# A change to a kernel

A Trainium2 kernel in raw Bass. Each change is traced through the code before it is run; then its result is given, and at the end why.

## The inputs

From the reference program:

~~~python
kernel_name = 'mk_gnn_preln_d4_gnn_r16_a83d61'
~~~

The reference program's inputs, by name, type and shape:

~~~text
x: float32 [3125, 128]
src: int32 [50000]
dst: int32 [50000]
edge_weight: float32 [50000]
L0_gnn_W0: float32 [128, 64]
L0_gnn_b0: float32 [64]
L0_gnn_W1: float32 [128, 64]
L0_gnn_b1: float32 [64]
L0_gnn_fc0: float32 [64, 1]
L0_gnn_bf0: float32 [1]
L0_gnn_fc1: float32 [64, 1]
L0_gnn_bf1: float32 [1]
L1_gnn_W_lin: float32 [128, 128]
L1_gnn_b_lin: float32 [128]
L1_gnn_W_att: float32 [256, 4]
L1_gnn_b_att: float32 [4]
L2_gnn_Wq1: float32 [128, 512]
L2_gnn_bq1: float32 [512]
L2_gnn_Wk1: float32 [128, 512]
L2_gnn_bk1: float32 [512]
L2_gnn_Wv1: float32 [128, 512]
L2_gnn_bv1: float32 [512]
L2_gnn_Ws1: float32 [128, 512]
L2_gnn_bs1: float32 [512]
L2_gnn_Wq2: float32 [512, 256]
L2_gnn_bq2: float32 [256]
L2_gnn_Wk2: float32 [512, 256]
L2_gnn_bk2: float32 [256]
L2_gnn_Wv2: float32 [512, 256]
L2_gnn_bv2: float32 [256]
L2_gnn_Ws2: float32 [512, 128]
L2_gnn_bs2: float32 [128]
L3_gnn_ln_gamma: float32 [128]
L3_gnn_ln_beta: float32 [128]
L3_gnn_W: float32 [128, 256]
L3_gnn_b: float32 [128]
~~~

## The kernel

This version passes the check below. Parts that the changes do not touch are left out, as marked.

~~~python
import concourse.bass as bass
from concourse import mybir
from contextlib import ExitStack
class Steps:
    def __init__(self, eng, sem, i, per, first=0):
        self.eng, self.sem, self.start, self.per, self.n = eng, sem, i * per + first, per, 0
    def did(self, ins):
        self.n += 1
        ins.then_inc(self.sem, 1)
    def link(self, ins):
        self.did(ins)
        self.eng.wait_ge(self.sem, self.start + self.n)
    def end(self):
        assert self.n == self.per, (self.n, self.per)
def gnn_stack(nc, a, out):
    f32, bf16, i32 = mybir.dt.float32, mybir.dt.bfloat16, mybir.dt.int32
    ALU, ACT, AX = mybir.AluOpType, mybir.ActivationFunctionType, mybir.AxisListType.X
    ds = bass.ds
    x_in, src_in, dst_in, w_in = a["x"], a["src"], a["dst"], a["edge_weight"]
    P, F = 128, 128
    N, E = x_in.shape[0], src_in.shape[0]
    NB = -(-N // P)
    NFULL = N // P
    NREST = N - NFULL * P
    NP = NB * P
    J = 400
    HU = 8
# ... lines 28 to 30 left out
    QU = 4
    S4 = 4
    U = S4 * HU
    G = -(-(E // P + NB) // U)
    T = G * U
    TQ = T // 4
# ... lines 37 to 40 left out
    BIG = float(2.0 ** 120)
# ... lines 42 to 47 stand in the diff
        def sb(name, shape, dt=f32):
            return ctx.enter_context(nc.sbuf_tensor(name, shape, dt))
        def sem(name):
            return ctx.enter_context(nc.semaphore(name))
        def dram(name, shape, dt=f32):
            return nc.dram_tensor(name, shape, dt, kind="Internal").ap()
        RW = (3, 2)
# ... lines 55 to 65 left out
        rows_h2 = dram("rows_of_h2_by_position", [P, T * F])
        rows_v2 = dram("rows_of_v2_by_position", [P, T * 256])
        x = sb("x_nodes", [P, NB, F])
        acc = sb("acc", [P, NB, 512])
        big = sb("big", [P, NB, 512])
        h2T = sb("h2T", [P, NP])
        rec = [sb("rec_s", [P, T, RW[0]]), sb("rec_d", [P, T, RW[1]])]
        blk = [sb("block_of_tile_s", [P, T], i32), sb("block_of_tile_d", [P, T], i32)]
        alpha = sb("alpha", [P, T, 4])
        ident = sb("ident", [P, P])
        iota_f = sb("iota_f", [P, P])
# ... lines 77 to 81 left out
        def view(base, at, shape, dt=f32):
            n = 1
            for s in shape:
                n *= s
            words = n if dt in (f32, i32) else n // 2
            v = base[:, at:at + words]
            if dt != f32:
                v = v.bitcast(dt)
            if len(shape) == 2:
                v = v.rearrange("p (a b) -> p a b", a=shape[0])
            if len(shape) == 3:
                v = v.rearrange("p (a b c) -> p a b c", a=shape[0], b=shape[1])
            return v
        def carve(at, shape, dt=f32):
            return view(work, at, shape, dt)
        accf = acc[:, :, :].rearrange("p a b -> p (a b)")
        bigf = big[:, :, :].rearrange("p a b -> p (a b)")
        ring = carve(0, [U, F])
        ring140 = carve(0, [U, 140])
# ... lines 101 to 114 stand in the diff
        ohTr = carve(0, [2, HU * P], bf16)
# ... lines 116 to 120 left out
        relw = sb("relw", [P, 2, HU, 5])
# ... lines 122 to 173 left out
        XR = 4 * P
        MASKS = 3076
        def masks(n):
            base, at = (accf, 0) if n < 2 else (bigf, 3 * NP)
# ... lines 178 to 180 left out
        pw = view(accf, 5124, [4, XR])
        run = view(accf, 7172, [4, XR])
        keyR = accf[:, 9220:9220 + XR]
        keyS = accf[:, 9732:9732 + T]
# ... lines 185 to 197 left out
        ps = ctx.enter_context(nc.psum_tensor("ps", [P, 8, 512], f32))
# ... lines 199 to 202 left out
        node1 = sb("node1", [P, NB, 16])
# ... lines 204 to 209 stand in the diff
        zE = sb("zE", [P, 2, HU, 4])
        aS = sb("aS", [P, 2 * HU, 4])
        xl = bigf[:, 0:NP].rearrange("p (b f) -> p b f", f=F)
        q2 = bigf[:, 0:2 * NP].rearrange("p (b f) -> p b f", f=256)
        s2 = bigf[:, 2 * NP:3 * NP].rearrange("p (b f) -> p b f", f=F)
        kv = [bigf[:, at:at + CB * 512].rearrange("p (b f) -> p b f", f=512) for at in (3 * NP, 2 * NP)]
        hT_all = accf[:, NP:2 * NP]
        wlinT = carve(5120, [P])
# ... lines 218 to 223 stand in the diff
        bv_part = carve(6528, [512], bf16)
# ... lines 225 to 260 left out
        s_gate = sem("gate")
# ... lines 262 to 266 left out
        s_rows = [sem(f"rows_moved{k}") for k in range(S4)]
# ... lines 268 to 276 left out
        block = ctx.enter_context(nc.Block())
# ... lines 278 to 286 left out
        def ph(name):
            if name not in made:
                made[name] = sem(name)
            return made[name]
        rounds = {n: r for r, n in enumerate(("L0h1", "L0h2", "L1C", "L2A", "L2D", "L3"))}
# ... lines 292 to 298 stand in the diff
        BANKS = [range(b, min(b + 4, NB)) for b in range(0, NB, 4)]
# ... lines 300 to 310 left out
        ROOTD = float(F) ** -0.5
        SORTED = {"keys_ready": 1, "degrees": 2, "bases": 3, "ends": 4}
# ... lines 313 to 320 stand in the diff
            return EARLIER.get(name, 0) * G * S4 + half_no(i, h)
# ... lines 322 to 328 left out
        def copied(i, h):
# ... lines 330 to 337 stand in the diff
            return ring512[h // 2][:, (h % 2) * HU:(h % 2 + 1) * HU, :]
        def rel_count(name, i, h):
            return (rel_rounds[name] * G * 2 + i * 2 + h // 2 + 1) * 16
        def loaded_blocks(engine, o, i, h):
            return [b for c in (0, QU) for b in nc.values_load_multi_w_load_instructions(
                blk[o][0:1, ds(i * U + h * HU + c, QU)], engines=[engine], min_val=0, max_val=NB - 1,
                skip_runtime_bounds_check_because="the sort counts block ends and takes the minimum with NB - 1")[1]]
        def tiles_of(i, h):
            return ds(i * U + h * HU, HU)
        def each_half(eng, half):
            with eng.Fori(0, G) as i:
                for h in range(S4):
                    half(i, h)
# ... lines 351 to 363 left out
        def _(sp):
# ... lines 365 to 373 left out
            def key_rows(o):
                sp.wait_ge(ph("keyT_written"), 16 * o + 16)
                with sp.Fori(0, NG // 2) as i:
                    for s in (0, 1):
                        sp.wait_ge(ph("key_rows_used"), o * NG + i * 2 + s + 1)
                        at = ds(i * 2 * HU + s * HU, HU)
# ... lines 380 to 456 left out
            sp.wait_ge(ph("kept"), KEPT["L1C"])
# ... lines 458 to 462 left out
            def rel_row_l2a(i, h):
                sp.wait_ge(ph("rel_used"), rel_rounds["L2A"] * G * S4 + half_no(i, h) + 1)
                rows_h = relT_dram[1][tiles_of(i, h), :].rearrange("t e -> (t e)")
                sp.dma_start(relB[:, h % 2, :], rows_h.partition_broadcast(P)).then_inc(s_relB[h % 2], 16)
            def rows_out(i, h):
                sp.wait_ge(s_gath[h], gathered("L2A", i))
                sp.sem_inc(s_gate, 1)
# ... lines 470 to 476 stand in the diff
            for h in range(S4):
# ... lines 478 to 486 left out
            for h in range(S4):
                sp.wait_ge(s_rows[h], copied(G - 1, h))
            for h in range(S4):
                rows_in(0, h)
            sp.wait_ge(ph("scored"), SCORED["L2A"])
# ... lines 492 to 498 left out
                sp.dma_start(bl2[:, c:c + w], a[f"L2_gnn_b{nm}2"].partition_broadcast(P)).then_inc(ph("wl2"), 16)
# ... lines 500 to 505 stand in the diff
                sp.wait_ge(ph("node_rows"), ROWS["n2b"] + i * 16 + 16)
                sp.sem_inc(ph("node_stored"), 1)
            sp.wait_ge(ph("stage_free"), FREE["n2b"])
            def rel_row_l2d(i, h):
                sp.wait_ge(ph("rel_used"), rel_rounds["L2D"] * G * S4 + half_no(i, h) + 1)
                rows_h = relT_dram[1][tiles_of(i, h), :].rearrange("t e -> (t e)")
                sp.dma_start(relB[:, h % 2, :], rows_h.partition_broadcast(P)).then_inc(s_relB[h % 2], 16)
            def values_out(i, h):
                sp.wait_ge(s_gath[h], gathered("L2D", i))
                sp.sem_inc(s_gate, 1)
# ... lines 516 to 522 stand in the diff
            for h in range(S4):
# ... lines 524 to 530 left out
            for h in (2, 3):
# ... lines 532 to 538 stand in the diff
                    values_in(i, h)
# ... lines 540 to 549 left out
        def _(pool):
            nc.gpsimd.memset(ident[:, :], 0.0).then_inc(s_cst, 1)
            nc.gpsimd.memset(lower, 1.0).then_inc(s_cst, 1)
            nc.gpsimd.iota(iota_f[:, :], [[1, P]], base=0, channel_multiplier=0, allow_small_or_imprecise_dtypes=True).then_inc(s_cst, 1)
            nc.gpsimd.iota(pidx[:, :], [[0, 1]], base=0, channel_multiplier=1, allow_small_or_imprecise_dtypes=True).then_inc(s_cst, 1)
            nc.gpsimd.iota(bval, [[1, 26]], base=0, channel_multiplier=0, allow_small_or_imprecise_dtypes=True).then_inc(s_cst, 1)
# ... lines 556 to 561 stand in the diff
                                    base=0, pattern=[[-1, P]], channel_multiplier=1).then_inc(s_cst, 1)
            nc.gpsimd.affine_select(out=lower, in_=lower, compare_op=ALU.is_gt, fill=0.0,
                                    base=0, pattern=[[1, P]], channel_multiplier=-1).then_inc(s_cst, 1)
            def gate(s, n):
                pool.wait_ge(s, n)
                pool.sem_inc(s_gate, 1)
            def scatter(o):
                def slots(i, h, free):
# ... lines 570 to 575 left out
                    at = slice(h * HU, (h + 1) * HU)
                    nc.gpsimd.tensor_copy(sc_idx[:, at], rowI[o][:, ds(j, HU)]).then_inc(s_cp, 1)
# ... lines 578 to 601 left out
            def gathers(name, o, table, width, landing):
                r = rounds[name]
                if name in RING and RING[name] == 0:
                    pool.sem_inc(ph("ring_free"), S4)
                def slots(i, h, again):
# ... lines 607 to 609 left out
                    nc.gpsimd.tensor_copy(idx_slot[:, h * HU:(h + 1) * HU],
                                          rec[o][:, tiles_of(i, h), 0].bitcast(i32)).then_inc(ph("indices"), 1)
                def fetch(h, ks):
                    for k in ks:
                        to = kv_slots(h)[:, k, :] if name == "L2D" else landing[:, h * HU + k, 0:width]
                        nc.gpsimd.indirect_dma_start(
                            to, None, table,
                            bass.IndirectOffsetOnAxis(ap=idx_slot[:, h * HU + k:h * HU + k + 1], axis=0)).then_inc(s_gath[h], 16)
# ... lines 618 to 624 stand in the diff
                            gate(s_rows[h], values_copied(i - 1, h))
                        if name == "L2D" and isinstance(i, int) and i == 0 and h >= 2:
                            gate(ph("n2b_evac"), NB + 2 + (h - 1) * HU)
                    elif not (isinstance(i, int) and i == 0):
# ... lines 629 to 655 left out
            gate(ph("xl_table"), 16 + 16 * NS)
# ... lines 657 to 662 stand in the diff
            nc.gpsimd.memset(accf[:, 7172:NB * 512], 0.0).then_inc(ph("L2C_zeroed"), 1)
            for h in range(3):
                gate(ph("sm_returned"), h + 1)
# ... lines 666 to 693 stand in the diff
            gathers("L3", 1, t_h3, F, ring)
        @block.vector
        def _(dve):
            V = nc.vector
            flow = Steps(dve, ph("flow"), 0, 0)
            link = flow.link
            def bc(v, n):
                return v.unsqueeze(len(v.shape)).to_broadcast(list(v.shape) + [n])
# ... lines 702 to 832 left out
            def one_hots(out_t, o, i, h, iota=iota_f[:, :]):
                return V.tensor_tensor(out_t, rec[o][:, tiles_of(i, h), 1:2].to_broadcast([P, HU, P]),
                                       iota.unsqueeze(1).to_broadcast([P, HU, P]), ALU.is_equal)
# ... lines 836 to 942 left out
            for n, bank in enumerate(BANKS):
                part = slice(bank[0], bank[-1] + 1)
# ... lines 945 to 963 left out
            def scores_first(i, h):
# ... lines 965 to 972 left out
                V.tensor_tensor(hi, bc(dhiF[:, tiles_of(i, h)], NB),
                                bval[:, 0:NB].unsqueeze(1).to_broadcast([P, HU, NB]), ALU.is_equal).then_inc(ph("L1_high"), 1)
            def scores_then(i, h):
# ... lines 976 to 981 left out
                V.tensor_tensor(two, ps[:, 2 * s:2 * s + 2, 0:416].rearrange("p c (z f) -> p c z f", f=4),
                                bc(hi, 4), ALU.mult).then_inc(ph("L1_picked"), 1)
                dve.wait_ge(ph("L1_picked"), m + 3)
                V.tensor_reduce(alpha[:, tiles_of(i, h), :], pick1.rearrange("p (k b f) -> p k f b", b=26, f=4), AX,
                                ALU.add).then_inc(ph("L1_scored"), 1)
# ... lines 987 to 992 stand in the diff
                link(V.tensor_scalar(keyS, blk[o][:, :], float(P), None, ALU.mult))
                link(V.tensor_tensor(keyS, keyS, rec[o][:, :, 1], ALU.add))
                link(V.tensor_scalar(padk, rec[o][:, :, 1], 0.0, -1.0e6, ALU.is_lt, ALU.mult))
                link(V.tensor_tensor(keyS, keyS, padk, ALU.add))
# ... lines 997 to 1000 left out
                link(V.tensor_tensor(keep[:, 1:XR], ky[:, 1:XR], ky[:, 0:XR - 1], ALU.is_equal))
                link(V.tensor_scalar(brk, keep, -1.0, BIG, ALU.add, ALU.mult))
                link(V.tensor_scalar(lead, ky, ky[:, 0:1], None, ALU.is_equal))
                link(V.tensor_scalar(notlead, lead, -1.0, BIG, ALU.add, ALU.mult))
# ... lines 1005 to 1010 stand in the diff
                link(V.tensor_tensor(ONE[:, 0:R], KF[:, 0:R], KL[:, 0:R], ALU.is_equal))
# ... lines 1012 to 1016 left out
            def softmax(n, H, show):
# ... lines 1018 to 1024 left out
                for h in range(H):
                    dve.wait_ge(ph("sm_turned"), (0, 4, 8)[n] + h + 1)
# ... lines 1027 to 1054 left out
                link(V.tensor_tensor_scan(RUN[:, 0:R][:, back], B1[:, 0:R][:, back], mf[:, back], 0.0, ALU.mult, ALU.add))
# ... lines 1056 to 1061 stand in the diff
                    link(V.scalar_tensor_tensor(tot[0:R, h, :], trail, ps[0:R, 6, 8 + h:9 + h], tot[0:R, h, :], ALU.mult, ALU.add))
# ... lines 1063 to 1073 left out
            def looked_up(name, i, h):
                v = looked[:, h % 2, :].rearrange("p (k f) -> p k f", f=4)
                dve.wait_ge(sig(name, "_looked"), half_no(i, h) + 3)
# ... lines 1077 to 1141 left out
                    V.tensor_tensor(prod[:, k % 4, :].rearrange("p (h c) -> p h c", h=4), q, g, ALU.mult).then_inc(sig("L2A", "_multiplied"), 1)
# ... lines 1143 to 1147 left out
                dve.sem_inc(ph("ring_free"), 1)
# ... lines 1149 to 1151 left out
                V.tensor_tensor(alpha[:, tiles_of(i, h), :], aS[:, sl, :], pl, ALU.add).then_inc(sig("L2A", "_scored"), 1)
            def one_hots_l2a(i, h):
                s = h % 2
                dve.wait_ge(sig("L2A", "_looked"), half_no(i, h) + 1)
                rel_one_hots("L2A", i, h, ohTq[:, s, :])
                rel_one_hots("L2A", i, h, ohT[:, s, :]).then_inc(ph("rel_used"), 1)
            def with_next(eng, half):
                with eng.Fori(0, G - 1) as i:
                    for h in range(S4):
                        half(i, h, (i, h + 1) if h < S4 - 1 else (i + 1, 0))
                for h in range(S4):
                    half(G - 1, h, (G - 1, h + 1) if h < S4 - 1 else None)
# ... lines 1164 to 1166 left out
            link(V.tensor_scalar(flags, bc(deg[1][:, :], 12), 0.0, None, ALU.is_gt))
            dve.sem_inc(ph("n2b_ready"), 1)
            with_next(dve, scores_l2a)
# ... lines 1170 to 1211 stand in the diff
            dve.sem_inc(ph("node_stored"), 1)
# ... lines 1213 to 1245 left out
                    V.tensor_tensor(q, q, kv_slots(h)[:, k, 0:256], ALU.mult).then_inc(sig("L2D", "_multiplied"), 1)
# ... lines 1247 to 1251 left out
                dve.sem_inc(ph("ring_free"), 1)
                dve.wait_ge(sig("L2D", "_reduced"), m * HU + HU + 4)
                V.tensor_copy(alpha[:, tiles_of(i, h), 0:2], aS[:, sl, 0:2]).then_inc(sig("L2D", "_scored"), 1)
# ... lines 1255 to 1320 left out
            for i in range(CH):
                part, at = slice(i * CB, (i + 1) * CB), 1024 + 2048 * (i % 2)
# ... lines 1323 to 1326 left out
        def _(act):
            A = nc.scalar
# ... lines 1329 to 1390 left out
            def norm(stage, i, to, what, x_):
                for b in range(i * CB, (i + 1) * CB):
                    A.activation(to[:, b, :], x_[:, b, :], what, bias=shift[:, b:b + 1], scale=inv[:, b:b + 1]).then_inc(ph("node_normed"), 1)
# ... lines 1394 to 1396 left out
            for n, bank in enumerate(BANKS):
                act.wait_ge(ph("node_turned"), TURNED["n1"] + n + 2)
                part = slice(bank[0] * P, (bank[-1] + 1) * P)
                A.activation(hT_all[:, part], psf[:, part], ACT.Copy).then_inc(ph("node_hT"), 1)
            def softmax_keys(n, H):
                act.wait_ge(ph("sm_keys_turned"), n + 1)
                A.activation(keyR[0:TQ, :], ps[0:TQ, 4, :], ACT.Copy).then_inc(ph("sm_keys_copied"), 1)
                act.wait_ge(ph("sm_ends_turned"), n + 1)
# ... lines 1405 to 1416 stand in the diff
            softmax(0, 4, True)
            act.wait_ge(s_relp, 3)
            act.wait_ge(s_relw, 32)
            A.activation(relTs[0:TQ, :, :].rearrange("p q e -> p (q e)"), ps[0:TQ, 7, :], ACT.Copy).then_inc(s_rele, 1)
            def exp_l1c(i, h):
                act.wait_ge(ph("L1C_dve"), half_no(i, h) * 5 + 3)
                A.activation(pE[:, h % 2, :, 0:4], zE[:, h % 2, :, :], ACT.Exp).then_inc(ph("L1C_exp"), 1)
            each_half(act, exp_l1c)
            def keep_h2(i):
# ... lines 1426 to 1428 left out
                A.activation(h2T[:, i * CN:(i + 1) * CN], psf[:, 0:CN], ACT.Copy).then_inc(ph("node_hT"), 1)
# ... lines 1430 to 1435 left out
            def sum_heads(i, h):
                s = h % 2
                m = half_no(i, h)
                act.wait_ge(sig("L2A", "_scored"), m + 1)
                for k in range(HU):
                    act.wait_ge(sig("L2A", "_multiplied"), m * HU + k + 5)
                    for hd in (2, 3):
                        q = prod[:, k % 4, hd * P:(hd + 1) * P]
                        ins = A.activation(q, q, ACT.Copy, accum_out=aS[:, s * HU + k, hd:hd + 1])
                    ins.then_inc(ph("L2A_summed"), 1)
            softmax_keys(1, 4)
# ... lines 1447 to 1464 stand in the diff
            act.wait_ge(ph("kept"), KEPT["L2C"])
            keep_flags(0)
            for i in range(CH):
                for h in range(4):
                    act.wait_ge(ph("n2b_o"), i * 4 + h + 1)
                    at = 2048 - 1024 * (h % 2)
# ... lines 1471 to 1501 left out
        def _(pe):
            M = nc.tensor
# ... lines 1504 to 1523 left out
            def find(o):
                def compare(i, s):
# ... lines 1526 to 1528 left out
                    for k in range(HU):
                        at = s * 1024 + k * P
# ... lines 1531 to 1533 left out
                def add_up(i, s):
# ... lines 1535 to 1538 left out
                    for k in range(HU):
                        to = ps[:, 4 + s, k * NB:(k + 1) * NB]
                        tile, part = slice(k * P, (k + 1) * P), slice(k * NB, (k + 1) * NB)
# ... lines 1542 to 1580 left out
                        pe.sem_inc(ph("ring_free"), 1)
# ... lines 1582 to 1640 left out
            for h in range(4):
                at = ps[:, 7, h * 129:(h + 1) * 129] if h < 3 else ps[:, 6, 0:129]
                M.matmul(at, wqT[:, h, :], wkT[:, h, :], start=True, stop=True)
            for h in range(4):
                at = ps[:, 5, h * 129:(h + 1) * 129] if h < 3 else ps[:, 6, 129:258]
# ... lines 1646 to 1663 left out
            def score(i, h):
                s = h % 2
                m = half_no(i, h)
                blocks = loaded_blocks(mybir.EngineType.PE, 0, i, h)
                pe.wait_ge(ph("L1_onehot"), m + 1)
                pe.wait_ge(ph("L1_picked"), m + 1)
                for k in range(HU):
                    bank, at = 2 * s + k // 4, (k % 4) * 104
# ... lines 1672 to 1679 left out
            each_half(pe, score)
            def softmax_keys(n, H):
                pe.wait_ge(ph("sm_keys"), n + 1)
# ... lines 1683 to 1688 stand in the diff
            def softmax(n, H, show):
                pe.wait_ge(ph("sm_scores"), n + 1)
                for h in range(H):
# ... lines 1692 to 1697 stand in the diff
                    M.transpose(ps[0:H, 5, 3 * P:3 * P + TQ], tot[0:TQ, 0:H, 0], ident[0:TQ, 0:TQ]).then_inc(ph("sm_row_ends"), 1)
# ... lines 1699 to 1709 stand in the diff
            def look_up(name, i, h, blocks, one_hots):
                pe.wait_ge(ph("rel_used"), rel_rounds[name] * G * S4 + half_no(i, h) + 3)
                pe.wait_ge(ph(name + "_read"), half_no(i, h) + 1)
                table = node12[:, :, :, :].rearrange("p b c f -> p b (c f)")
# ... lines 1714 to 1723 left out
            for what in ("_product", "_looked"):
                pe.sem_inc(ph("L1C" + what), 2)
# ... lines 1726 to 1729 left out
            def sums_c(i, h):
                m = half_no(i, h)
                blocks = blocks_of(1, i, h)
# ... lines 1733 to 1739 left out
                pe.sem_inc(ph("ring_free"), 1)
# ... lines 1741 to 1763 left out
            pe.sem_inc(sig("L2A", "_looked"), 2)
            pe.sem_inc(ph("L2A_summed"), 4)
            pe.sem_inc(sig("L2A", "_multiplied"), 4)
            pe.sem_inc(sig("L2A", "_reduced"), 4)
            def queries_l2a(i, h):
                s = h % 2
                m = half_no(i, h)
                blocks = blocks_of(1, i, h)
                pe.wait_ge(ph("rel_used"), rel_rounds["L2A"] * G * S4 + m + 3)
                for k in range(HU):
                    pe.wait_ge(sig("L2A", "_multiplied"), m * HU + k + 1)
                    M.matmul(ps[:, k % 4, :].unsqueeze(1), ohT[:, s, k * P:(k + 1) * P], big[:, ds(blocks[k], 1), :],
                             start=True, stop=True).then_inc(sig("L2A", "_q"), 1)
                look_up("L2A", i, h, blocks, ohTq)
# ... lines 1778 to 1800 stand in the diff
                last.then_inc(ph("n2b_fl"), 1)
            def by_heads(n, to, weights):
                for h in range(4):
                    last = M.matmul(to, acc[:, n, h * P:(h + 1) * P], weights(h), start=h == 0, stop=h == 3)
                return last
            pe.wait_ge(ph("n2b_ready"), 1)
            pe.wait_ge(ph("kept"), KEPT["L2C"])
# ... lines 1808 to 1832 left out
            def queries_l2d(i, h):
                s = h % 2
                m = nth("L2D", i, h)
                blocks = blocks_of(1, i, h)
# ... lines 1837 to 1843 left out
                pe.sem_inc(sig("L2D", "_looked"), 1)
# ... lines 1845 to 1855 left out
            def sums_f(i, h):
                m = half_no(i, h)
                blocks = blocks_of(1, i, h)
# ... lines 1859 to 1865 left out
                pe.sem_inc(ph("ring_free"), 1)
# ... lines 1867 to 1914 left out
~~~

## The check

Each version is built for the chip and then run in the instruction-level simulator with its race detector on. The run must end, and the outputs must be finite and agree with the reference within bounds. A version can fail by a data race, a semaphore race, a deadlock, NaN or inf, wrong values, a read of memory that it has not written, or a refusal by the build. The simulator fills memory that was never written with NaN and refuses most reads of bytes that still belong to an earlier tile. The race detector takes semaphore waits and drains, with what follows from them, as order. Queue order serves between TensorE's matmuls and transposes, except in the row-tile case below; on another engine it does not order a compute instruction's write after an earlier compute instruction's read, whatever the distance. It also counts as data races, when nothing orders them, two engines on one PSUM bank and 32-partition quadrant, reads included; two matmuls from different row tiles of one tiling mode into one bank and quadrant; and two Pool instructions in which different Q7 cores both read or both write the same 16 partitions, the cores being counted from each operand's start partition. A wait on an engine's compute instruction covers its earlier compute instructions. Most reads of SBUF or PSUM bytes last written under another tensor's name are refused, padding included.

## Change 1, to the kernel above

~~~diff
--- before.py
+++ after.py
@@ -42,6 +42,11 @@
     NG = J // HU
     NS = 5
     JQ = J // 4
+    WN = 32
+    PER = P // WN
+    NWIN = NB * PER
+    XH = -(-NB * (PER - 1) // HU)
+    NX = XH * HU
     assert 0 < EP <= P and P * JM + EP * HU == E and CH * CB == NB and NG % NS == 0 and NG % 2 == 0 and G * U >= (E + NB * (P - 1)) // P
     ctx = ExitStack()
     with ctx:
@@ -101,14 +106,20 @@
         ring256 = carve(0, [U, 256])
         ring512 = [carve(0, [2 * HU, 512]), view(accf, 0, [2 * HU, 512])]
         oh = carve(4480, [2 * HU, P])
-        ohm = carve(6528, [2 * HU, P], bf16)
         ohTb = carve(7552, [2, HU * P], bf16)
         zero_b = carve(9664, [512], bf16)
         l0_small = carve(9920, [6, 32])
         relB = carve(10240, [2, HU * P], bf16)
         ohT = carve(8192, [2, HU * P])
         ohTq = carve(4480, [2, HU * P], bf16)
-        ohw = carve(4480, [4, 512])
+        ohw = carve(4480, [2, HU * P])
+        in_window = carve(6528, [2, HU * WN])
+        rel_w = carve(7040, [T])
+        rel_x = carve(10240, [NX])
+        alpha_x = carve(10240 + NX, [NX, 4])
+        window_f = carve(10240 + 5 * NX, [NX])
+        window_x = carve(10240 + 6 * NX, [NX], i32)
+        tile_x = carve(10240 + 7 * NX, [NX], i32)
         prod = carve(5504, [4, 512])
         ohv = carve(8192, [2 * HU, P])
         zero_f = carve(10752, [512], bf16)
@@ -204,6 +215,8 @@
         node12 = sb("node12", [P, NB, 3, 4], bf16)
         node11 = sb("node11", [P, NB, 3, 4], bf16)
         sums = sb("sums", [P, NB, 4])
+        tile_no = sb("tile_no", [P, 4])
+        tile_cols = sb("tile_cols", [P, 3, 4])
         tmN = sb("tmN", [P, NB])
         rest = view(accf, 12000, [NB, 4])
         pE = sb("pE", [P, 2, HU, 4])
@@ -218,6 +231,13 @@
         flT = carve(5120, [2, CN], bf16)
         wkv2 = carve(7552, [4, 512])
         ws2 = carve(9600, [4, 128])
+        picks = view(bigf, 0, [4, NX])
+        extra_no = view(bigf, 4 * NX, [NX])
+        passed = view(bigf, 5 * NX, [4, NX])
+        window_of = blk[0]
+        by_window = accf.rearrange("p (c j) -> p c j", j=WN)
+        extras_from, extras_to, window_less_extra = (accf[:, 11408 + 416 * n:11408 + 416 * n + T] for n in range(3))
+        assert T <= 416 and NX <= 128
         rec_s_words = rec[0][:, :, :].rearrange("p t w -> p (t w)")
         bl2 = rec_s_words[:, 0:896]
         flags = rec_s_words[:, 896:896 + 12 * NB].rearrange("p (b f) -> p b f", f=12)
@@ -292,7 +312,8 @@
         rel_rounds = {n: r for r, n in enumerate(("L1", "L1C", "L2A", "L2D"))}
         EARLIER = {"L0h2": 1, "L3": 2, "L2D": 1}
         SHARED = {"L0h1": "sum", "L0h2": "sum", "L3": "sum", "L2A": "dot", "L2D": "dot"}
-        RING = {"L0h2": 0, "L1C": 1, "L2A": 2, "L2C": 3, "L2D": 4, "L2F": 5}
+        HALVES = G * S4
+        RING = {"L0h2": 0, "L1C": HALVES, "L2A": 2 * HALVES, "L2C": 3 * HALVES, "L2D": 4 * HALVES + XH, "L2F": 5 * HALVES + XH}
         CLOSED = {"L0h1": 1, "L0h2": 2, "L1C": 3, "L2F": 4, "L3": 5}
         KEPT = {"L0h1": 1, "L1C": 2, "L2C": 3}
         SCORED = {"L1": 1, "L2A": 2, "L2D": 3}
@@ -313,8 +334,6 @@
         SENT = [NG // NS - (h == NS - 1) for h in range(NS)]
         VALUES = [2 * SENT[g] * HU * 16 + CB * 16 for g in range(NS)]
         assert NS == CH
-        BY_ACT = (1, 3)
-        OTHERS = [k for k in range(HU) if k not in BY_ACT]
         def half_no(i, h):
             return i * S4 + h
         def nth(name, i, h):
@@ -330,8 +349,10 @@
             return (2 * (NG // 2) if h < 2 else 2 * G) * 16 + (i + 1) * 16
         def reloaded(i, h):
             return copied(G - 1, h) + (i + 1) * 16
+        def extras_loaded(e):
+            return reloaded(G - 1, e % S4) + (e // S4 + 1) * HU * 16
         def values_copied(i, h):
-            return reloaded(G - 1, h) + (i + 1) * 16
+            return reloaded(G - 1, h) + -(-(XH - h) // S4) * HU * 16 + (i + 1) * 16
         def values_reloaded(i, h):
             return values_copied(G - 1, h) + (i + 1) * 16
         def kv_slots(h):
@@ -470,7 +491,7 @@
                 sp.dma_start(rows_h2[:, ds((i * U + h * HU) * F, HU * F)].rearrange("p (k f) -> p k f", f=F),
                              ring[:, h * HU:(h + 1) * HU, :]).then_inc(s_rows[h], 16)
             def rows_in(i, h):
-                sp.wait_ge(ph("ring_free"), RING["L2C"] * G * S4 + half_no(i, h) + 1)
+                sp.wait_ge(ph("ring_free"), RING["L2C"] + half_no(i, h) + 1)
                 sp.sem_inc(s_gate, 1)
                 sp.dma_start(ring[:, h * HU:(h + 1) * HU, :],
                              rows_h2[:, ds((i * U + h * HU) * F, HU * F)].rearrange("p (k f) -> p k f", f=F)).then_inc(s_rows[h], 16)
@@ -500,6 +521,16 @@
             with sp.Fori(1, G) as i:
                 for h in range(S4):
                     rows_in(i, h)
+            sp.wait_ge(ph("extras_known"), 1)
+            for e in range(XH):
+                h = e % S4
+                sp.wait_ge(ph("ring_free"), RING["L2C"] + HALVES + e + 1)
+                for c in (0, QU):
+                    tiles = nc.values_load_multi_w_load_instructions(
+                        tile_x[0:1, e * HU + c:e * HU + c + QU], engines=[mybir.EngineType.SP], min_val=0, max_val=T - 1,
+                        skip_runtime_bounds_check_because="the table holds tile numbers or zero")[1]
+                    for k in range(QU):
+                        sp.dma_start(ring[:, h * HU + c + k, :], rows_h2[:, ds(tiles[k] * F, F)]).then_inc(s_rows[h], 16)
             for i in range(CH):
                 sp.wait_ge(ph("node_filled"), FILLED["n2b"] + i + 1)
                 sp.dma_start(table_rows(t_kv, i), kv[i % 2]).then_inc(ph("node_rows"), 16)
@@ -516,7 +547,7 @@
                 sp.dma_start(rows_v2[:, ds((i * U + h * HU) * 256, HU * 256)].rearrange("p (k f) -> p k f", f=256),
                              kv_slots(h)[:, :, 256:512]).then_inc(s_rows[h], 16)
             def values_in(i, h):
-                sp.wait_ge(ph("ring_free"), RING["L2F"] * G * S4 + half_no(i, h) + 1)
+                sp.wait_ge(ph("ring_free"), RING["L2F"] + half_no(i, h) + 1)
                 sp.sem_inc(s_gate, 1)
                 sp.dma_start(ring256[:, h * HU:(h + 1) * HU, :],
                              rows_v2[:, ds((i * U + h * HU) * 256, HU * 256)].rearrange("p (k f) -> p k f", f=256)).then_inc(s_rows[h], 16)
@@ -532,7 +563,7 @@
                 values_out(G - 1, h)
             for h in range(S4):
                 sp.wait_ge(s_rows[h], values_copied(G - 1, h))
-            sp.wait_ge(ph("ring_free"), RING["L2F"] * G * S4 + S4)
+            sp.wait_ge(ph("ring_free"), RING["L2F"] + S4)
             sp.sem_inc(ph("values_kept"), 1)
             with sp.Fori(0, G) as i:
                 for h in range(S4):
@@ -556,6 +587,7 @@
             nc.gpsimd.iota(iotaT, [[1, T]], base=0, channel_multiplier=0, allow_small_or_imprecise_dtypes=True).then_inc(s_cst, 1)
             nc.gpsimd.iota(padb[:, JM:JE], [[1, HU]], base=T * P - EP * HU, channel_multiplier=HU, allow_small_or_imprecise_dtypes=True).then_inc(s_cst, 1)
             nc.gpsimd.memset(one_column[:, :], 1.0)
+            nc.gpsimd.iota(tile_no[:, :], [[1, 4]], base=0, channel_multiplier=4, allow_small_or_imprecise_dtypes=True).then_inc(ph("tile_numbers"), 1)
             nc.gpsimd.memset(ones, 1.0).then_inc(s_cst, 1)
             pool.wait_ge(s_cst, 8)
             nc.gpsimd.affine_select(out=ident[:, :], in_=ident[:, :], compare_op=ALU.not_equal, fill=1.0,
@@ -618,7 +650,7 @@
                 def half(i, h, nxt, again):
                     gate(ph("indices"), r * G * S4 + half_no(i, h) + 1)
                     if name in RING:
-                        gate(ph("ring_free"), RING[name] * G * S4 + half_no(i, h) + 1)
+                        gate(ph("ring_free"), RING[name] + half_no(i, h) + 1)
                         if name == "L2A" and not (isinstance(i, int) and i == 0):
                             gate(s_rows[h], copied(i - 1, h))
                         if name == "L2D" and not (isinstance(i, int) and i == 0):
@@ -657,6 +689,15 @@
             gathers("L1C", 1, t_xl, 140, ring140)
             gate(ph("node_rows"), ROWS["n2"] + 16 * CH)
             gathers("L2A", 1, t_h2, F, ring)
+            gate(ph("sm_turned"), 5)
+            nc.gpsimd.iota(extra_no, [[1, NX]], base=0, channel_multiplier=0, allow_small_or_imprecise_dtypes=True).then_inc(ph("extra_numbers"), 1)
+            gate(ph("extra_numbers"), 1)
+            gate(ph("tile_cols_kept"), 1)
+            for to, c in ((picks, 0), (passed, 1)):
+                for q in range(4):
+                    nc.gpsimd.tensor_scalar(to[0:TQ, q, :], extra_no[0:TQ, :], tile_cols[0:TQ, c, q:q + 1], None, ALU.is_ge).then_inc(ph("extra_numbers"), 1)
+            gate(ph("extra_numbers"), 9)
+            nc.gpsimd.tensor_tensor(picks[0:TQ, :, :], picks[0:TQ, :, :], passed[0:TQ, :, :], ALU.subtract).then_inc(ph("picks_made"), 1)
             gate(ph("sm_carried"), 4)
             for at, end in ((0, 1028), (1540, 2052), (2564, 3076)):
                 nc.gpsimd.memset(accf[:, at:end], 0.0)
@@ -666,28 +707,6 @@
                 nc.gpsimd.memset(tot[:, h, :], 0.0)
                 nc.gpsimd.memset(pw[:, h, :], 0.0).then_inc(ph("L2C_zeroed"), 1)
             gate(ph("sm_back"), 4)
-            def tile_weights(i, h):
-                s = h % 2
-                nc.gpsimd.tensor_copy(relw[:, s, :, 0:1], rec[1][:, tiles_of(i, h), 1:2]).then_inc(ph("L2C_weights"), 1)
-                nc.gpsimd.tensor_copy(relw[:, s, :, 1:5], alpha[:, tiles_of(i, h), :]).then_inc(ph("L2C_weights"), 1)
-            def last_head(i, h, nxt):
-                s = h % 2
-                m = half_no(i, h)
-                gate(ph("L2C_weights"), m * 2 + 2)
-                for k in range(HU):
-                    if k == 4 and nxt:
-                        gate(ph("L2C_product"), m * HU + 4)
-                        tile_weights(*nxt)
-                    if k in OTHERS:
-                        gate(ph("L2C_product"), m * HU + k + 1)
-                        nc.gpsimd.tensor_scalar(ohw[:, k % 4, 3 * P:4 * P], iota_f[:, :], relw[:, s, k, 0:1],
-                                                relw[:, s, k, 4:5], ALU.is_equal, ALU.mult).then_inc(ph("L2C_helped"), 1)
-            tile_weights(0, 0)
-            with pool.Fori(0, G - 1) as i:
-                for h in range(S4):
-                    last_head(i, h, (i, h + 1) if h < S4 - 1 else (i + 1, 0))
-            for h in range(S4):
-                last_head(G - 1, h, (G - 1, h + 1) if h < S4 - 1 else None)
             gate(ph("node_rows"), ROWS["n2b"] + 16 * CH)
             gathers("L2D", 1, t_kv, 512, None)
             gate(ph("node_rows"), ROWS["n3"] + 16 * CH)
@@ -987,6 +1006,36 @@
                 dve.wait_ge(ph("L1_scored"), m + 1)
             ahead(dve, scores_first, scores_then)
             link(V.scalar_tensor_tensor(alpha[:, :, :], alpha[:, :, :], 0.2, alpha[:, :, :], ALU.mult, ALU.max))
+            def windows_of_tiles():
+                first_key = ps[:, 6, 0:T]
+                gap, last = accf[:, 3076:3076 + T], accf[:, 3508:3508 + T]
+                keyI, endI = (accf[:, 3940 + 432 * n:3940 + 432 * n + T].bitcast(i32) for n in range(2))
+                dve.wait_ge(ph("first_keys"), 1)
+                link(V.tensor_scalar(gap, first_key, 0.0, 1.0e6 + 1.0 + (P - WN), ALU.is_lt, ALU.mult))
+                link(V.tensor_tensor(keyI, first_key, gap, ALU.add))
+                link(V.tensor_single_scalar(window_of[:, :], keyI, 5, ALU.arith_shift_right))
+                link(V.tensor_single_scalar(endI, window_of[:, :], PER - 1, ALU.bitwise_or))
+                link(V.tensor_copy(last, endI))
+                link(V.tensor_tensor(last[:, 0:T - 1], window_of[:, 1:T], endI[:, 0:T - 1], ALU.min))
+                link(V.tensor_tensor(gap, last, window_of[:, :], ALU.subtract))
+                link(V.tensor_tensor_scan(extras_to, gap, gap, 0.0, ALU.add, ALU.max))
+                link(V.tensor_tensor(extras_from, extras_to, gap, ALU.subtract))
+                link(V.scalar_tensor_tensor(window_less_extra, window_of[:, :], 1.0, extras_from, ALU.add, ALU.subtract))
+                dve.sem_inc(ph("extras_counted"), 1)
+            def window_tables():
+                link(V.scalar_tensor_tensor(rel_w, window_of[:, :], float(-WN), keyS, ALU.mult, ALU.add))
+                dve.wait_ge(ph("extra_rows"), 1)
+                link(V.tensor_tensor(window_f, ps[:, 4, NX:2 * NX], extra_no, ALU.add))
+                link(V.tensor_scalar(window_f, window_f, float(NWIN - 1), None, ALU.min))
+                link(V.scalar_tensor_tensor(rel_x, window_f, float(-WN), ps[:, 4, 0:NX], ALU.mult, ALU.add))
+                shifted, shifted_x = extras_from.bitcast(i32), extras_to[0:1, 0:NX].bitcast(i32)
+                link(V.tensor_single_scalar(shifted, window_of[:, :], 2, ALU.arith_shift_right))
+                link(V.scalar_tensor_tensor(window_of[:, :], shifted, float(3 * PER), window_of[:, :], ALU.mult, ALU.add))
+                link(V.tensor_copy(window_x[0:1, :], window_f[0:1, :]))
+                link(V.tensor_single_scalar(shifted_x, window_x[0:1, :], 2, ALU.arith_shift_right))
+                link(V.scalar_tensor_tensor(window_x[0:1, :], shifted_x, float(3 * PER), window_x[0:1, :], ALU.mult, ALU.add))
+                link(V.tensor_copy(tile_x[0:1, :], ps[0:1, 4, 2 * NX:3 * NX]))
+                dve.sem_inc(ph("extras_known"), 1)
             def softmax_keys(n, o, H):
                 R = TQ
                 keep, brk, lead, notlead, trail, nottrail = masks(n)
@@ -1005,6 +1054,8 @@
                 link(V.tensor_scalar(trail, ky, ky[:, XR - 1:XR], None, ALU.is_equal))
                 link(V.tensor_scalar(nottrail, trail, -1.0, BIG, ALU.add, ALU.mult))
                 (KF, KL, CONT, ONE, A1, B1, AN, BN, CNN) = (rows[0:H, k, :] for k in range(9))
+                if n == 1:
+                    windows_of_tiles()
                 dve.wait_ge(ph("sm_ends_copied"), n + 1)
                 link(V.memset(CONT, 0.0))
                 link(V.tensor_tensor(CONT[:, 1:R], KF[:, 1:R], KL[:, 0:R - 1], ALU.is_equal))
@@ -1056,6 +1107,8 @@
                 link(V.memset(DR[:, R - 1:R], 0.0))
                 link(V.tensor_tensor(DR[:, 0:R - 1], RUN[:, 1:R], CONT[:, 1:R], ALU.mult))
                 dve.sem_inc(ph("sm_carry"), 1)
+                if n == 1:
+                    window_tables()
                 dve.wait_ge(ph("sm_carried"), 2 * n + 2)
                 for h in range(H):
                     link(V.scalar_tensor_tensor(tot[0:R, h, :], lead, ps[0:R, 6, h:h + 1], tot[0:R, h, :], ALU.mult, ALU.add))
@@ -1170,42 +1223,50 @@
             dve.wait_ge(sig("L2A", "_scored"), G * S4 + 2)
             dve.sem_inc(ph("scored"), 1)
             softmax(1, 4, False)
-            def plain_one_hots(i, h):
-                s = h % 2
-                one_hots(ohm[:, s * HU:(s + 1) * HU, :], 1, i, h).then_inc(ph("L2C_plain"), 1)
-            def first_head(i, h, k):
-                s = h % 2
-                m = half_no(i, h)
-                dve.wait_ge(ph("L2C_weights"), m * 2 + 2)
+            def plain_one_hots(m, s, rel):
+                V.tensor_tensor(in_window[:, s, :].rearrange("p (k j) -> p k j", j=WN), bc(rel, WN),
+                                iota_f[:, 0:WN].unsqueeze(1).to_broadcast([P, HU, WN]), ALU.is_equal).then_inc(ph("L2C_plain"), 1)
+            def weighted_one_hots(m, s, weights):
                 dve.wait_ge(ph("L2C_plain"), m + 1)
-                dve.wait_ge(ph("L2C_product"), m * HU + k + 2)
-                V.tensor_tensor(ohw[:, k % 4:k % 4 + 2, 0:P], ohm[:, s * HU + k:s * HU + k + 2, :],
-                                relw[:, s, k:k + 2, 1:2].to_broadcast([P, 2, P]), ALU.mult).then_inc(ph("L2C_onehot"), 1)
-            def values_l2c(i, h, nxt):
-                s = h % 2
-                m = half_no(i, h)
-                blocks = loaded_blocks(mybir.EngineType.DVE, 1, i, h)
-                def add(k):
-                    dve.wait_ge(ph("L2C_product"), m * HU + k + 1 + 4)
-                    part = acc[:, ds(blocks[k], 1), :]
-                    V.tensor_tensor(part, part, ps[:, k % 4, :].unsqueeze(1), ALU.add).then_inc(ph("L2C_added"), 1)
+                V.tensor_tensor(ohw[:, s, :].rearrange("p (k h j) -> p k h j", h=4, j=WN),
+                                in_window[:, s, :].rearrange("p (k j) -> p k j", j=WN).unsqueeze(2).to_broadcast([P, HU, 4, WN]),
+                                bc(weights, WN), ALU.mult).then_inc(ph("L2C_onehot"), 1)
+            def of_tiles(i, h):
+                return half_no(i, h), h % 2, rel_w[:, tiles_of(i, h)], alpha[:, tiles_of(i, h), :], window_of, i * U + h * HU
+            def of_extras(e):
+                at = slice(e * HU, (e + 1) * HU)
+                return HALVES + e, e % 2, rel_x[:, at], alpha_x[:, at, :], window_x, e * HU
+            def values_l2c(now, nxt):
+                m, s, _, _, table, first = now
+                windows = [w for c in (0, QU) for w in nc.values_load_multi_w_load_instructions(
+                    table[0:1, ds(first + c, QU)], engines=[mybir.EngineType.DVE], min_val=0, max_val=(NB - 1) * 4 * PER + PER - 1,
+                    skip_runtime_bounds_check_because="windows are node numbers over 32, at most the last block's last")[1]]
                 for k in range(HU):
-                    if k in (0, 2):
-                        first_head(i, h, k + 2)
-                    elif k == HU - 2 and nxt:
-                        first_head(*nxt, 0)
-                    dve.wait_ge(ph("L2C_added"), m * HU + k + 4)
-                    add(k)
+                    dve.wait_ge(ph("L2C_product"), m * HU + k + 1)
+                    dve.wait_ge(ph("L2C_added"), m * HU + k + HU)
+                    part = by_window[:, ds(windows[k], 4, PER), :]
+                    V.tensor_tensor(part, part, ps[:, k, 0:4 * WN].rearrange("p (h j) -> p h j", j=WN), ALU.add).then_inc(ph("L2C_added"), 1)
+                    if k == 1 and nxt:
+                        plain_one_hots(nxt[0], nxt[1], nxt[2])
                     if k == 3 and nxt:
-                        plain_one_hots(*nxt)
-            plain_one_hots(0, 0)
-            first_head(0, 0, 0)
+                        weighted_one_hots(nxt[0], nxt[1], nxt[3])
+                dve.sem_inc(ph("ring_free"), 1)
+            dve.wait_ge(ph("sm_back"), 4)
+            dve.wait_ge(ph("extras_back"), 4)
+            plain_one_hots(0, 0, rel_w[:, 0:HU])
+            weighted_one_hots(0, 0, alpha[:, 0:HU, :])
             dve.wait_ge(ph("sm_returned"), 4)
             for at in (1028, 2052, 4612, 6660):
                 link(V.memset(accf[:, at:at + 512], 0.0))
             dve.wait_ge(ph("L2C_zeroed"), 4)
-            with_next(dve, values_l2c)
-            dve.wait_ge(ph("L2C_added"), G * U + 4)
+            with dve.Fori(0, G - 1) as i:
+                for h in range(S4):
+                    values_l2c(of_tiles(i, h), of_tiles(*((i, h + 1) if h < S4 - 1 else (i + 1, 0))))
+            for h in range(S4):
+                values_l2c(of_tiles(G - 1, h), of_tiles(G - 1, h + 1) if h < S4 - 1 else of_extras(0))
+            for e in range(XH):
+                values_l2c(of_extras(e), of_extras(e + 1) if e < XH - 1 else None)
+            dve.wait_ge(ph("L2C_added"), T + NX + HU)
             dve.sem_inc(ph("kept"), 1)
             dve.wait_ge(ph("wl2"), 144)
             link(V.tensor_scalar(bl2[:, 0:256], bl2[:, 0:256], ROOTD, None, ALU.mult))
@@ -1405,12 +1466,17 @@
                 A.activation(rows[0:H, 0, 0:TQ], ps[0:H, 5, 0:TQ], ACT.Copy)
                 A.activation(rows[0:H, 1, 0:TQ], ps[0:H, 5, P:P + TQ], ACT.Copy).then_inc(ph("sm_ends_copied"), 1)
             def softmax(n, H, show, factor=1.0):
+                if n == 1:
+                    act.wait_ge(ph("tile_cols_turned"), 1)
+                    A.activation(tile_cols[0:TQ, :, :].rearrange("p c q -> p (c q)"), ps[0:TQ, 4, 0:12], ACT.Copy).then_inc(ph("tile_cols_kept"), 1)
                 for h in range(H):
                     act.wait_ge(ph("sm_shifted"), (0, 4, 8)[n] + h + 1)
                     A.activation(pw[0:TQ, h, :], pw[0:TQ, h, :], ACT.Exp).then_inc(ph("sm_exp"), 1)
                 if not show:
                     for h in range(H):
                         act.wait_ge(ph("sm_returned"), (0, 0, 4)[n] + h + 1)
+                        if n == 1:
+                            A.activation(alpha_x[:, :, h], ps[:, h, T:T + NX], ACT.Copy).then_inc(ph("extras_back"), 1)
                         A.activation(alpha[:, :, h].rearrange("p (r q) -> p q r", q=4),
                                      ps[:, h, 0:T].rearrange("p (q r) -> p q r", q=4), ACT.Copy, scale=factor).then_inc(ph("sm_back"), 1)
             softmax_keys(0, 4)
@@ -1447,18 +1513,6 @@
             act.sem_inc(sig("L2A", "_scored"), 2)
             each_half(act, sum_heads)
             softmax(1, 4, False)
-            def weigh_heads(i, h):
-                s = h % 2
-                m = half_no(i, h)
-                act.wait_ge(ph("L2C_weights"), m * 2 + 2)
-                act.wait_ge(ph("L2C_plain"), m + 1)
-                for k in range(HU):
-                    act.wait_ge(ph("L2C_product"), m * HU + k + 1)
-                    for hd in (0,) * (k >= HU - 2) + (1, 2) + (3,) * (k in BY_ACT):
-                        ins = A.activation(ohw[:, k % 4, hd * P:(hd + 1) * P], ohm[:, s * HU + k, :], ACT.Copy,
-                                           scale=relw[:, s, k, 1 + hd:2 + hd])
-                    ins.then_inc(ph("L2C_scaled"), 1)
-            each_half(act, weigh_heads)
             def keep_flags(i):
                 act.wait_ge(ph("n2b_fl"), i + 1)
                 A.activation(flT[0:12, i % 2, :], psf[0:12, 1024:1024 + CN], ACT.Copy).then_inc(ph("n2b_flT"), 1)
@@ -1683,6 +1737,8 @@
                 for q in range(4):
                     last = M.transpose(ps[0:TQ, 4, q * P:(q + 1) * P], keyS.rearrange("p (r q) -> p r q", q=4)[:, :, q], ident[:, :])
                 last.then_inc(ph("sm_keys_turned"), 1)
+                if n == 1:
+                    M.matmul(ps[:, 6, 0:T], ident[:, 0:1].to_broadcast([P, P]), keyS, start=True, stop=True).then_inc(ph("first_keys"), 1)
                 pe.wait_ge(ph("sm_keys_copied"), n + 1)
                 M.transpose(ps[0:H, 5, 0:TQ], keyR[0:TQ, 0:1].to_broadcast([TQ, H]), ident[0:TQ, 0:TQ])
                 M.transpose(ps[0:H, 5, P:P + TQ], keyR[0:TQ, XR - 1:XR].to_broadcast([TQ, H]), ident[0:TQ, 0:TQ]).then_inc(ph("sm_ends_turned"), 1)
@@ -1692,6 +1748,13 @@
                     for q in range(4):
                         last = M.transpose(ps[0:TQ, h, q * P:(q + 1) * P], alpha[:, :, h].rearrange("p (r q) -> p r q", q=4)[:, :, q], ident[:, :])
                     last.then_inc(ph("sm_turned"), 1)
+                if n == 1:
+                    pe.wait_ge(ph("extras_counted"), 1)
+                    for c, row in enumerate((extras_from, extras_to, window_less_extra)):
+                        for q in range(4):
+                            last = M.transpose(ps[0:TQ, 4, c * 4 + q:c * 4 + q + 1], row[0:1, :].rearrange("p (r q) -> p r q", q=4)[:, :, q],
+                                               ident[0:1, 0:1])
+                    last.then_inc(ph("tile_cols_turned"), 1)
                 for part in (0, 1):
                     pe.wait_ge(ph("sm_local"), 2 * n + part + 1)
                     M.transpose(ps[0:H, 5, 2 * P:2 * P + TQ], tot[0:TQ, 0:H, XR - 1], ident[0:TQ, 0:TQ])
@@ -1699,11 +1762,21 @@
                     pe.wait_ge(ph("sm_carry"), 2 * n + part + 1)
                     M.transpose(ps[0:TQ, 6, 0:H], rows[0:H, 10, 0:TQ], ident[0:H, 0:H])
                     M.transpose(ps[0:TQ, 6, 8:8 + H], rows[0:H, 11, 0:TQ], ident[0:H, 0:H]).then_inc(ph("sm_carried"), 1)
+                    if n == 1 and part == 0:
+                        pe.wait_ge(ph("picks_made"), 1)
+                        for c, of in enumerate((lambda q: keyR[0:TQ, q * P:(q + 1) * P],
+                                                lambda q: tile_cols[0:TQ, 2, q:q + 1].to_broadcast([TQ, P]),
+                                                lambda q: tile_no[0:TQ, q:q + 1].to_broadcast([TQ, P]))):
+                            for q in range(4):
+                                last = M.matmul(ps[:, 4, c * NX:(c + 1) * NX], of(q), picks[0:TQ, q, :], start=q == 0, stop=q == 3)
+                        last.then_inc(ph("extra_rows"), 1)
                 if not show:
                     for h in range(H):
                         pe.wait_ge(ph("sm_weights"), (0, 0, 4)[n] + h + 1)
                         for q in range(4):
                             last = M.transpose(ps[:, h, q * TQ:(q + 1) * TQ], pw[0:TQ, h, q * P:(q + 1) * P], ident[0:TQ, 0:TQ])
+                        for q in range(4 if n == 1 else 0):
+                            last = M.matmul(ps[:, h, T:T + NX], pw[0:TQ, h, q * P:(q + 1) * P], picks[0:TQ, q, :], start=q == 0, stop=q == 3)
                         last.then_inc(ph("sm_returned"), 1)
             softmax_keys(0, 4)
             softmax(0, 4, True)
@@ -1778,23 +1851,18 @@
             softmax_keys(1, 4)
             each_half(pe, queries_l2a)
             softmax(1, 4, False)
-            pe.sem_inc(ph("L2C_product"), 4)
-            pe.sem_inc(ph("L2C_added"), 4)
-            pe.wait_ge(ph("sm_back"), 4)
-            def values_l2c(i, h):
-                m = half_no(i, h)
-                pe.wait_ge(s_rows[h], reloaded(i, h))
+            pe.sem_inc(ph("L2C_added"), HU)
+            def values_l2c(m, h, loaded):
+                pe.wait_ge(s_rows[h], loaded)
+                pe.wait_ge(ph("L2C_onehot"), m + 1)
                 for k in range(HU):
-                    if k in OTHERS:
-                        pe.wait_ge(ph("L2C_helped"), m * len(OTHERS) + OTHERS.index(k) + 1)
-                    if k in (0, 2, 4):
-                        pe.wait_ge(ph("L2C_onehot"), m * 3 + k // 2 + 1)
-                    pe.wait_ge(ph("L2C_scaled"), m * HU + k + 1)
-                    pe.wait_ge(ph("L2C_added"), m * HU + k + 1)
-                    M.matmul(ps[:, k % 4, :], ring[:, h * HU + k, :], ohw[:, k % 4, :], start=True, stop=True).then_inc(ph("L2C_product"), 1)
-                pe.wait_ge(ph("L2C_product"), m * HU + HU + 4)
-                pe.sem_inc(ph("ring_free"), 1)
-            each_half(pe, values_l2c)
+                    if k % QU == 0:
+                        pe.wait_ge(ph("L2C_added"), m * HU + k + QU)
+                    M.matmul(ps[:, k, 0:4 * WN], ring[:, h * HU + k, :], ohw[:, h % 2, k * P:(k + 1) * P],
+                             start=True, stop=True).then_inc(ph("L2C_product"), 1)
+            each_half(pe, lambda i, h: values_l2c(half_no(i, h), h, reloaded(i, h)))
+            for e in range(XH):
+                values_l2c(HALVES + e, e % S4, extras_loaded(e))
             def turn_flags(i):
                 for b in range(CB):
                     last = M.transpose(psf[0:12, 1024 + b * P:1024 + (b + 1) * P], flags[:, i * CB + b, :], ident[:, :])
~~~

### Trace

1. Hunks in order.
- Constants: WN=32, PER=4, NWIN=4·NB, XH, NX=8·XH.
- Carves: `ohm` goes; `ohw` becomes [2,1024]; new `in_window`, `rel_w`, `rel_x`, `alpha_x`, `window_f`, `window_x`, `tile_x`.
- New tensors `tile_no`, `tile_cols`.
- Views: `picks`, `extra_no`, `passed` in bigf; `by_window`, `extras_from`, `extras_to`, `window_less_extra` in accf; `window_of` is blk[0].
- `RING` is counted in halves, plus XH; `BY_ACT` goes; `extras_loaded` and `values_copied` are new counts.
- SP: `rows_in` and `values_in` thresholds, and the extra row loads from `rows_h2`.
- Pool: `tile_no`, `extra_no`, `picks`; the weight helpers go.
- DVE: `windows_of_tiles`, `window_tables`, and a rewritten L2C.
- ACT: the `tile_cols` copy, the `alpha_x` copies; `weigh_heads` goes.
- PE: `first_keys`, column transposes, `extra_rows`, extra weights, and L2C over banks 0 to 7.

2. Sizes. `bval` has 26 entries and `hi` slices it by NB, and pick1 has b=26, so NB=26. XH = ceil(78/8) = 10 and NX = 80. The assert allows T up to 416; with T=416, TQ=104. `ohw` is 4480..6528, `in_window` 6528..7040, `rel_w` 7040..7456, below 7552. The extra tables are 10240..10880, inside the span that `zero_f` (10752..11008) already needs. `extras_*` end at 12240+416=12656, under 26·512=13312. These fit.

3. Are the windows right? `first_keys` multiplies a broadcast of ident column 0, so every output row is keyS on partition 0. A tile that begins with a pad holds 128b−1−1e6, assuming a pad mark of −1; the gap adds 1000097 and gives 128b+96, the block's last window. `last` is min(next window, block end), so the gaps in a block telescope to at most 3 and the total to at most 78, under NX=80. The scan gives max(gap+state, gap), the running sum. `picks` is (x>=from)−(x>=to), one tile per used x. Unused x has zero weight and tile 0. The arithmetic closes.

4. Index into acc: w + 12·(w>>2) = 16b + (w&3), and step 4 visits the four heads. The largest start is 25·16+3=403, whose last visited index is 403+12=415, inside 416. Whether the builder's bound for `ds(windows[k], 4, PER)` counts 403+16=419 is not printed, so nothing rests on it.

5. PSUM. Bank 6 takes `first_keys` (416 columns), read by linked DVE instructions before `extras_counted`; PE writes bank 6 again only after `sm_carry`. Bank 4 takes 12 columns, which ACT copies and signals with `tile_cols_kept`. Pool gates on that before `picks_made`, and PE waits for `picks_made` before the `extra_rows` matmuls into bank 4. Banks 0..3 take columns 416..496 with a start matmul after transposes; by the Trainium skill's PSUM page a start clears bits and not data, so the transposed weights stay. L2C overwrites banks 0..7 only after `L2C_onehot`, which DVE raises after waiting for `sm_back` 4 and `extras_back` 4. Closed.

6. Who writes `tile_no` before PE reads it? Pool's iota near the start. PE waits for `picks_made`, a later Pool instruction, and that wait covers the iota. `extra_no`, read by DVE in `window_tables`, is ordered through `extra_rows` ← `picks_made` ← `extra_numbers` 9 (1+8 increments). The bigf words 0..720 overlay big, which PE read in L2A; the gate on `sm_turned` 5 is a PE increment issued after those matmuls. Closed.

7. L2C counts. PE pre-increments `L2C_added` by 8. At m=0, k=0 PE needs 4 and at k=4 it needs 8: met. At m=1, k=0 it needs 12, so four adds are done and banks 0..3 are free. DVE's own wait is m·8+k+8, its previous add. The end is T+NX+8, consistent. `ring_free` gets one per half, HALVES+XH in all, matching `RING`. `extras_loaded(0)` is reloaded(G−1,0)+128, for eight DMAs of 16. Closed.

8. Lifetime of accf around `window_tables`. DVE's printed order in the second carry pass is: `link(... DR ...)`, `dve.sem_inc(ph("sm_carry"), 1)`, then for n==1 `window_tables()`, then `dve.wait_ge(ph("sm_carried"), 2 * n + 2)`. For n=1 this increment is the fourth, the one PE awaits with part=1: 2·1+1+1=4. PE then performs two transposes into bank 6, the second raising `sm_carried` to 4.
Pool's printed order is `gate(ph("sm_carried"), 4)`, three memsets of accf (0..1028, 1540..2052, 2564..3076), then `nc.gpsimd.memset(accf[:, 7172:NB * 512], 0.0)`, i.e. 7172..13312, with no other gate between.

9. What does `window_tables` touch there? Its first line, `link(V.scalar_tensor_tensor(rel_w, window_of[:, :], float(-WN), keyS, ALU.mult, ALU.add))`, reads keyS at 9732..10148. Later `shifted` writes `extras_from` at 11408..11824 and `shifted_x` writes partition 0 of `extras_to` at 11824..11904. All lie inside 7172..13312.

10. Does something order them anyway? Pool's memset needs `sm_carried` 4, hence PE, hence `sm_carry` 4, which fired before `window_tables` began. The `extra_rows` wait orders DVE after PE's part 0, not Pool after DVE. `extras_known` is raised at the end of `window_tables`, and the only printed wait on it is SP's. The link semaphore is waited on by DVE alone. PE's part 1 waits are `sm_local` and `sm_carry`, both issued by DVE before the tables. In the other direction, DVE waits for `sm_returned` and `L2C_zeroed` only after the tables. Nothing orders Pool's write against DVE's read of keyS, nor Pool's write against DVE's two scratch writes.

11. Effect. Before the change, nothing DVE printed between that increment and its wait for `L2C_zeroed` used 7172 and up: among other things it used tot, lead, trail and bank 6, and the narrow Pool memsets were shaped round lead and trail. Now keyS may be zeroed before `rel_w` is formed, or shifted windows may be left in acc after it was cleared. The values may come out intact in one timing, but the missing order is there on every schedule.

12. Other places. `windows_of_tiles` uses scratch 3076..4788, probably under tot, before softmax 1 fills it; the view's line is left out. `extras_to` covers `rest` at 12000, whose uses are left out. Neither is needed.

13. Weighing: counts, sizes, banks and window arithmetic hold. The unordered accf accesses of steps 8 to 10 are certain and come before any output exists. The forecast is a data race between Pool's large memset and DVE's `window_tables`, first on keyS.

Verdict before the run: it fails with a data race (chance of passing: 6 in 100).

### Result

The version failed with a data race.

~~~text
RaceCondition: Single-core race (core 0)
WRITE(acc) without proper synchronization with prior op READ(acc) which is DVE instruction #4325, but this WRITE is only synchronized with DVE instructions through #4324.
Prior Instruction I-8131 : DVE TensorScalarPtr out=[dt.float32@work_set+7040:[[11264, 128], [1, 416]]] in=[dt.int32@block_of_tile_s_set:[[416, 128], [1, 416]], -32, dt.float32@acc_set+9732:[[12800, 128], [1, 416]]] op0=AluOpType.mult reverse0=False op1=AluOpType.add reverse1=False apply_transpose=False is_tensor_scalar_addr=False is_scalar_tensor_tensor=True is_tensor_tensor_scan=False negate_second_output=False  update:S[flow]++1
Current Instruction I-4450 :  PL Memset out=[dt.float32@acc_set+7172:[[12800, 128], [1, 5628]]] mode=Const constant=0  update:S[L2C_zeroed]++1
  F
~~~

## Trying a fix

Steps 8 to 10 found this: DVE I-8131 is `rel_w` reading keyS at acc+9732, and Pool I-4450 clears 5628 words from acc+7172. Pool needs a wait that covers all of `window_tables`, scratch writes included; `extras_known`, raised at its end, supplies that.

~~~diff
--- before.py
+++ after.py
@@ -702,4 +702,5 @@
             for at, end in ((0, 1028), (1540, 2052), (2564, 3076)):
                 nc.gpsimd.memset(accf[:, at:end], 0.0)
+            gate(ph("extras_known"), 1)
             nc.gpsimd.memset(accf[:, 7172:NB * 512], 0.0).then_inc(ph("L2C_zeroed"), 1)
             for h in range(3):
~~~

DVE raises `extras_known` once, after linked instructions, so the wait covers the keyS read and both scratch writes. No cycle arises: `window_tables` waits for `extra_rows`, which needs Pool's earlier `picks_made`. DVE awaits `L2C_zeroed` only later. The three narrower memsets miss the tables' words. The remaining risk is a second fault behind this one, in left-out lines that share `work` or accf, or in the new L2C loop; passing is more likely than not. Chance of passing: 72 in 100.

The patched version passed the check.

The run confirms that the added gate closes the race and that no second fault shows; it was not run on a chip. The patch cures the fault: `extras_known` comes after the last linked table instruction. It gives up the overlap of Pool's large memset with `window_tables`. The gate could also stand before the three narrower memsets. The forecast's doubts about `work`, accf and the L2C loop rested partly on left-out lines.

## Why change 1 failed

The deciding rule is the message's: the write needs an order after the read. The Trainium skill's overview page says that engines run in parallel and that order comes only through semaphores. Before the change, no printed DVE line between the fourth `sm_carry` increment and the wait for `L2C_zeroed` used the words that Pool's large memset clears, so `gate(ph("sm_carried"), 4)` was enough as far as the printed lines show.

A chip lacks the order too. The same page calls unsynchronised access a real hazard. Zeroed keys, shifted windows zeroed before their use, or windows left in the accumulator are possible. Timing may hide it (not run).

The trace in hindsight. The forecast was right; steps 8 to 10 decided it.

Step 2 is false: "so NB=26". The 26 entries only bound NB; the message's row of 12800 words gives NB=25. XH is still 10 and NX 80, and 12656 lies under 12800.

Step 3's "at most 78" should be 75. Step 4's "25·16+3=403" should be 24·16+3=387, with 399 the last index inside 400, and its "403+16=419" should be 387+16=403. The "7172..13312" of steps 8 and 9 ends at 12800.

Step 2's T=416 is confirmed. Step 11 on earlier DVE use, and step 12, rest partly on left-out lines. The patched version settles step 4's slice bound for this build, and step 12's doubts for the simulator only.

To carry over. When work is inserted after an engine's semaphore increment, follow that increment to every engine it releases, directly or through another engine, and compare what those engines overwrite with what the inserted work still reads or writes.
